# A change to a kernel

A Trainium2 kernel in raw Bass. Each change is traced through the code before it is run; then its result is given, and at the end why.

## The inputs

The reference program's inputs, by name, type and shape:

~~~text
L0_attn_x: float32 [8, 256, 128]
L0_attn_W_w: float32 [3072, 128]
L0_attn_W_b: float32 [3072]
L0_attn_out_w: float32 [128, 1024]
L0_attn_out_b: float32 [128]
L0_ffn_weight: float32 [128, 128]
L1_attn_in_proj_w: float32 [4, 512, 128]
L1_attn_conv_w: float32 [4, 256, 1, 4]
L1_attn_conv_b: float32 [4, 256]
L1_attn_x_proj_w: float32 [4, 40, 256]
L1_attn_dt_proj_w: float32 [4, 256, 8]
L1_attn_dt_proj_b: float32 [4, 256]
L1_attn_A_log: float32 [4, 256, 16]
L1_attn_D_skip: float32 [4, 256]
L1_attn_out_proj_w: float32 [4, 128, 256]
L1_attn_ln_w: float32 [4, 128]
L1_attn_ln_b: float32 [4, 128]
L1_attn_fnorm_w: float32 [128]
L1_attn_fnorm_b: float32 [128]
L1_ffn_router_w: float32 [16, 128]
L1_ffn_router_bias: float32 [16]
L1_ffn_up_proj: float32 [16, 128, 64]
L1_ffn_gate_proj: float32 [16, 128, 64]
L1_ffn_down_proj: float32 [16, 64, 128]
L1_ffn_sh_gate: float32 [128, 128]
L1_ffn_sh_up: float32 [128, 128]
L1_ffn_sh_down: float32 [128, 128]
L2_attn_wq_lin: float32 [128, 128]
L2_attn_bq_lin: float32 [128]
L2_attn_wk_lin: float32 [128, 128]
L2_attn_bk_lin: float32 [128]
L2_attn_wv_lin: float32 [128, 128]
L2_attn_bv_lin: float32 [128]
L2_attn_wq_loc: float32 [128, 128]
L2_attn_bq_loc: float32 [128]
L2_attn_wk_loc: float32 [128, 128]
L2_attn_bk_loc: float32 [128]
L2_attn_wv_loc: float32 [128, 128]
L2_attn_bv_loc: float32 [128]
L2_attn_wo: float32 [128, 128]
L2_attn_bo: float32 [128]
L2_attn_wg1: float32 [384, 128]
L2_attn_bg1: float32 [128]
L2_attn_wg2: float32 [128, 128]
L2_attn_bg2: float32 [128]
L2_attn_rel_bias: float32 [129, 16]
L2_attn_ln_g: float32 [128]
L2_attn_ln_b: float32 [128]
L2_ffn_router_w: float32 [128, 16]
L2_ffn_router_b: float32 [16]
L2_ffn_w1: float32 [16, 128, 256]
L2_ffn_b1: float32 [16, 256]
L2_ffn_w2: float32 [16, 256, 128]
L2_ffn_b2: float32 [16, 128]
L3_attn_Wqg: float32 [128, 1280]
L3_attn_Wkv: float32 [128, 1280]
L3_attn_Wout: float32 [1024, 128]
L3_ffn_qweights: int32 [6, 128, 128]
L3_ffn_scales: float32 [6, 128, 8]
L3_ffn_biases: float32 [6, 128]
L3_ffn_lora_a: float32 [6, 32, 128]
L3_ffn_lora_b: float32 [6, 128, 32]
L3_ffn_ln_gamma: float32 [3, 128]
L3_ffn_ln_beta: float32 [3, 128]
~~~

## The kernel

This version passes the check below. Parts that the changes do not touch are left out, as marked.

~~~python
from contextlib import ExitStack
import numpy as np
import concourse.bass as bass
from concourse import mybir
F32 = mybir.dt.float32
BF16 = mybir.dt.bfloat16
I32 = mybir.dt.int32
U32 = mybir.dt.uint32
ALU = mybir.AluOpType
ACT = mybir.ActivationFunctionType
AX_X = mybir.AxisListType.X
P = 128
B, S = 8, 256
# ... lines 14 to 51 left out
    K.live_sems = []
# ... lines 53 to 56 left out
def chain(eng, sem):
    count = [0]
    eng.sem_clear(sem)
    def link(ins):
        count[0] += 1
        ins.then_inc(sem, 1)
        eng.wait_ge(sem, count[0])
# ... lines 64 to 73 left out
def norm_vector(K, N, dve, link, src, n, before=None):
# ... lines 75 to 99 left out
def norm_pool(K, N, pool, n):
    pool.wait_ge(N.stats, n + 1)
    pool.sem_inc(N.pool, 1)
    pool.tensor_scalar(N.rs[:, :], N.mv[:, :, 1], EPS, None, ALU.add).then_inc(N.pool, 1)
    pool.wait_ge(N.pool, 2 * (n + 1))
    pool.tensor_tensor(N.rs[:, :], N.rs[:, :], K.neg_half[:, 0:TS], ALU.pow).then_inc(N.rstd, 1)
# ... lines 106 to 113 left out
        K.scope = scope
# ... lines 115 to 215 left out
def over_sequences(eng, slot, slots, tail):
    def main(now, last, nxt):
        for i in range(slots):
            slot(i, now, last, nxt)
    main((0, 0), None, (1, 1))
    with eng.Fori(0, (B - 2) // 2) as pair:
        for d in (1, 2):
            main((pair * 2 + d, d % 2), (pair * 2 + (d - 1), 1 - d % 2), (pair * 2 + (d + 1), 1 - d % 2))
    main((B - 1, 1), (B - 2, 0), None)
    for i in range(tail):
        slot(i, None, (B - 1, 1), None)
# ... lines 227 to 229 left out
def stage_softmax_attention(K, tag):
    nc = K.nc
    H, DH = 16, 64
    G = H // 2
    with ExitStack() as scope:
        K.scope = scope
        sb = K.sb
        N = Norm(K, tag)
# ... lines 238 to 255 left out
        TAIL = ADD + 1
        v_of = {G - 1: 0, 0: 1, 1: 2, 2: 3}
        v_part = lambda n: (n % 2, n // 2)
        with nc.Block() as block:
            K.start_loads(block, tag)
            @block.vector
            def _(dve):
# ... lines 263 to 277 left out
                def prepare(i, s, q):
                    xs = lambda j: K.x[:, bass.ds(s * W + j * P, P)]
                    if i == STATS:
                        link = chain(dve, link_s)
                        for j in range(TS):
                            k = dve.bn_stats(N.bn[:, j, :], xs(j))
                        link(k)
                        for j in range(TS):
                            k = dve.bn_aggr(N.mv[:, j, :], N.bn[:, j, :])
                        k.then_inc(N.stats, 1)
                    if i == APPLY:
                        dve.wait_ge(N.rstd, s + 1)
                        for j in range(TS):
                            k = dve.tensor_scalar(N.out[:, j * P:(j + 1) * P], xs(j), N.mv[:, j, 0:1],
                                                  N.rs[:, j:j + 1], ALU.subtract, ALU.mult)
                        k.then_inc(N.xn, 1)
                    if i == XT:
                        dve.wait_ge(N.xt, s + 1)
                        dve.tensor_copy(xnt[:, q, :], K.ps[7][:, 0:W]).then_inc(xnt_ready, 1)
                    if i == G - 1:
                        values(s, q, 0)
                def slot(i, now, last, nxt):
# ... lines 300 to 326 left out
                    if nxt:
                        prepare(i, *nxt)
# ... lines 329 to 339 left out
                for i in range(G):
                    prepare(i, 0, 0)
                queries_keys(0, 0)
                over_sequences(dve, slot, G, TAIL)
            @block.gpsimd
            def _(pool):
                with pool.Fori(0, B) as s:
                    norm_pool(K, N, pool, s)
            @block.scalar
            def _(act):
                act.sem_inc(exp_ready, 2)
                act.sem_inc(pt_ready, 2)
                def slot(i, now, last, nxt):
                    if now:
                        for h in (2 * i, 2 * i + 1):
                            g = now[0] * H + h
                            act.wait_ge(max_ready, g + 1)
                            act.wait_ge(pt_ps, g + 1)
                            for t in range(TS):
                                k = act.activation(probs[:, h % 4, t, :], K.ps[2 + h % 2][:, t * S:(t + 1) * S],
                                                   ACT.Exp, bias=nmax[:, h, t:t + 1],
                                                   accum_out=rsum[:, h, t:t + 1])
                            k.then_inc(exp_ready, 1)
                    at = lagged(i, 1, G, now, last)
                    if at:
                        s, q, p = at
                        act.wait_ge(av_ps, s * G + p + 1)
                        for h in (2 * p, 2 * p + 1):
                            act.wait_ge(pt_ps, s * H + h + 5)
                            act.activation(probst[:, h % 4, :, :], K.ps[4 + h % 2][:, :], ACT.Copy).then_inc(pt_ready, 1)
                over_sequences(act, slot, G, 1)
            @block.tensor
            def _(pe):
# ... lines 373 to 390 left out
                def slot(i, now, last, nxt):
# ... lines 392 to 455 left out
                over_sequences(pe, slot, G, TAIL)
# ... lines 457 to 591 left out
def stage_gated_experts(K, tag):
    nc = K.nc
    G = E // 2
    NG = G + 1
    NP = B // 2
    with ExitStack() as scope:
        K.scope = scope
# ... lines 599 to 605 left out
        (gate_ps, up_ps, silu_ready, gated_ready, hid_ready, own_ps, down_done, yt_ready, y_ps, added) = make_sems(
            K, tag, "gate_product up_product silu_ready gated_ready hidden_ready own_spread down_issued yt_ready "
# ... lines 608 to 616 left out
        with nc.Block() as block:
# ... lines 618 to 637 left out
            def _(dve):
# ... lines 639 to 643 left out
                for p in range(NP + 1):
                    for e in range(NG):
                        g = p * NG + e
                        if p < NP:
                            dve.wait_ge(silu_ready, g + 1)
# ... lines 649 to 691 left out
            def _(act):
# ... lines 693 to 696 left out
                for p in range(NP + 1):
                    for e in range(NG):
                        g = p * NG + e
                        if p < NP:
# ... lines 701 to 703 left out
                            act.activation(silu[:, g % 2, :], gate_bank(g)[:, :], ACT.Silu).then_inc(silu_ready, 1)
# ... lines 705 to 714 left out
            def _(pe):
                pe.wait_ge(K.loaded["m1"], 16)
                STEPS = {2: "xt", 3: "logits", 6: "combt"}
                def gate_up(g):
                    p, e = divmod(g, NG)
                    if g >= 2:
                        pe.wait_ge(silu_ready, g - 1)
# ... lines 722 to 771 left out
        K.scope = scope
# ... lines 773 to 911 left out
        K.scope = scope
# ... lines 913 to 938 left out
def state_space_layers(K, tag, m):
# ... lines 940 to 950 left out
    with ExitStack() as scope:
        K.scope = scope
        N = Norm(K, tag)
# ... lines 954 to 965 left out
        def over_units(eng, slot, tail):
            at = lambda l, s, q: (l, s, q) if s < B else (l + 1, s - B, q) if l + 1 < L else None
            def main(l, s, q, last):
                for i in range(NP):
                    slot(i, (l, s, q), last, at(l, s + 1, 1 - q) if isinstance(s, int) else (l, s + 1, 1 - q),
                         at(l, s + 2, q) if isinstance(s, int) else (l, s + 2, q))
            for l in range(L):
                main(l, 0, 0, (l - 1, B - 1, 1) if l > 0 else None)
                with eng.Fori(0, 2) as pair:
                    for d in (1, 2):
                        main(l, pair * 2 + d, d % 2, (l, pair * 2 + (d - 1), 1 - d % 2))
                for s in range(5, B):
                    main(l, s, s % 2, (l, s - 1, 1 - s % 2))
            for i in range(tail):
                slot(i, None, (L - 1, B - 1, 1), None, None)
        def before_units(prepare):
            for i in range(NP):
                prepare(i, None, (0, 0, 0))
            for i in range(NP):
                prepare(i, (0, 0, 0), (0, 1, 1))
# ... lines 986 to 990 left out
        with nc.Block() as block:
# ... lines 992 to 1007 left out
            def _(dve):
# ... lines 1009 to 1036 left out
                def prepare(i, nxt, after):
                    if after and i == 2:
                        l, s, q = after
                        a = s + l * B
                        xs = lambda t: xm[:, bass.ds(s * W + t * P, P)]
                        link = chain(dve, dve_s)
                        if nxt:
                            dve.wait_ge(bias_ready, a)
                        if l > 0:
                            dve.wait_ge(done, a - B + 3)
                        else:
                            dve.wait_ge(xm_ready, s + 1)
                        for t in range(TS):
                            k = dve.bn_stats(N.bn[:, t, :], xs(t))
                        link(k)
                        for t in range(TS):
                            k = dve.bn_aggr(N.mv[:, t, :], N.bn[:, t, :])
                        k.then_inc(N.stats, 1)
                    if nxt and i == 4:
                        l, s, q = nxt
                        b = s + l * B
                        dve.wait_ge(dt_sum, b + 1)
                        dve.wait_ge(relu_ready, b + 1)
                        dve.tensor_tensor(flat(dt[:, q, :, :]), K.ps[7][:, :], flat(vw[:, :, :]), ALU.add).then_inc(dt_ready, 1)
# ... lines 1061 to 1068 left out
                def slot(i, now, last, nxt, after):
# ... lines 1070 to 1091 left out
                    prepare(i, nxt, after)
# ... lines 1093 to 1097 left out
                def prepare_first(i, nxt, after):
                    prepare(i, nxt, after)
# ... lines 1100 to 1107 left out
                over_units(dve, slot, 3)
            @block.gpsimd
            def _(pool):
# ... lines 1111 to 1115 left out
                def prepare(i, nxt, after):
                    if after and i == 3:
                        if nxt:
                            pool.wait_ge(N.xn, after[1] + after[0] * B)
                        a = after[1] + after[0] * B
                        pool.wait_ge(N.stats, a + 1)
                        pool.sem_inc(N.pool, 1)
                        pool.tensor_scalar(nb[:, :], N.mv[:, :, 0], -1.0, None, ALU.mult).then_inc(mean_ready, 1)
                        pool.tensor_scalar(N.rs[:, :], N.mv[:, :, 1], EPS, None, ALU.add).then_inc(N.pool, 1)
                        pool.wait_ge(N.pool, 2 * (a + 1))
                        pool.tensor_tensor(N.rs[:, :], N.rs[:, :], K.neg_half[:, 0:TS], ALU.pow).then_inc(N.rstd, 1)
                        pool.wait_ge(mean_ready, a + 1)
                        pool.wait_ge(N.rstd, a + 1)
                        pool.tensor_tensor(nb[:, :], nb[:, :], N.rs[:, :], ALU.mult).then_inc(bias_ready, 1)
                    if nxt and i == 5:
                        l, s, q = nxt
                        b = s + l * B
                        pool.wait_ge(dt_ready, b + 1)
                        pool.tensor_tensor(du[:, q, :, :], dt[:, q, :, :], xc[:, q, :, :], ALU.mult).then_inc(dus_ready, 1)
                def slot(i, now, last, nxt, after):
                    at = lagged(i, 1, NP, now, last)
                    if at:
                        l, s, q, j = at
                        u = s + l * B
                        g = u * NP + j
                        pool.wait_ge(loaded[j // 2], u * 16 + 16)
                        if not (isinstance(u, int) and g < 4):
                            pool.wait_ge(sum_done, g - 3)
                        pool.wait_ge(h_ready, g + 3)
                        pool.tensor_tensor(hc[:, j % 4, :, :, :], h[:, j % 4, :, :, :], c_rows(j),
                                           ALU.mult).then_inc(hc_ready, 1)
                    if now and i + 2 in BY_POOL:
                        l, s, q = now
                        u = s + l * B
                        g = u * NP + i + 2
                        pool.wait_ge(dus_ready, u + 1)
                        pool.wait_ge(loaded[(i + 2) // 2], u * 16 + 16)
                        if not (isinstance(u, int) and g < 4):
                            pool.wait_ge(h_ready, g - 1)
                        pool.tensor_tensor(dbu[:, (i + 2) % 4, :, :, :], both(du[:, q, :, :]), b_rows(i + 2),
                                           ALU.mult).then_inc(dbu_pool, 1)
                    prepare(i, nxt, after)
                    if not now and i == 0:
                        route_gpsimd(K, ahead, pool, 0)
                before_units(prepare)
                over_units(pool, slot, 1)
            @block.scalar
            def _(act):
                def prepare(i, nxt, after):
# ... lines 1165 to 1172 left out
                    if nxt and i == 1:
                        act.wait_ge(dt_ps, b + 1)
                        act.activation(flat(va[:, :, :]), K.ps[7][:, :], ACT.Abs).then_inc(abs_ready, 1)
                        act.wait_ge(abs_ready, b + 1)
                        act.activation(ve[:, :, :], va[:, :, :], ACT.Exp, scale=-1.0).then_inc(exp_ready, 1)
                    if nxt and i == 2:
                        act.wait_ge(exp_ready, b + 1)
                        act.activation(vu[:, :, :], ve[:, :, :], ACT.Identity, bias=K.ones[:, 0:1]).then_inc(plus_ready, 1)
                        act.wait_ge(plus_ready, b + 1)
                        act.activation(va[:, :, :], vu[:, :, :], ACT.Identity, bias=K.ones[:, 0:1],
                                       scale=-1.0).then_inc(part_ready, 1)
# ... lines 1184 to 1190 stand in the diff
                        act.wait_ge(bias_ready, a + 1)
                        if nxt:
                            act.wait_ge(N.xt, a)
                        for t in range(TS):
                            k = act.activation(N.out[:, t * P:(t + 1) * P], xm[:, bass.ds(s * W + t * P, P)], ACT.Identity,
                                               bias=nb[:, t:t + 1], scale=N.rs[:, t:t + 1])
                        k.then_inc(N.xn, 1)
                    if after and i == 5:
                        act.wait_ge(N.xt, a + 1)
                        act.activation(xpad[:, q, KC - 1:KC - 1 + S], K.ps[7][:, 0:S], ACT.Identity,
                                       bias=f(l, "lnb"), scale=f(l, "lnw")).then_inc(xn_ready, 1)
                    if after and i == 7:
# ... lines 1203 to 1226 left out
                def slot(i, now, last, nxt, after):
                    if now:
                        l, s, q = now
                        u = s + l * B
                        if i + 1 < NP:
                            decays(l, u, q, i + 1)
                        elif nxt:
                            act.wait_ge(dt_ready, u + 2)
                            input_scale(u + 1, 1 - q)
                            decays(nxt[0], u + 1, 1 - q, 0)
                    if last and i == 4:
                        l, s, q = last
                        act.wait_ge(out_ps, s + l * B + 1)
                        res = K.x if l + 1 == L else xm
                        act.activation(res[:, bass.ds(s * W, W)], y_bank(q)[:, 0:W], ACT.Copy).then_inc(done, 1)
                    prepare(i, nxt, after)
                    if not now and i == 3:
                        route_scalar(K, ahead, act, 0, "xnt")
# ... lines 1245 to 1249 left out
                before_units(prepare)
# ... lines 1251 to 1254 left out
                over_units(act, slot, 5)
            @block.tensor
            def _(pe):
                def prepare(i, nxt, after):
# ... lines 1259 to 1273 left out
                    if after and i == 5:
                        a = after[1] + after[0] * B
# ... lines 1276 to 1284 left out
                    if after and i == 6:
                        l, s, q = after
# ... lines 1287 to 1302 left out
                def slot(i, now, last, nxt, after):
                    prepare(i, nxt, after)
# ... lines 1305 to 1335 left out
                def prepare_all(i, nxt, after):
                    prepare(i, nxt, after)
# ... lines 1338 to 1341 left out
                over_units(pe, slot, 4)
def stage_window_linear_attention(K, tag):
    nc = K.nc
    H, DH = 16, 8
    G = H // 4
# ... lines 1347 to 1354 left out
    with ExitStack() as scope:
        K.scope = scope
        sb = K.sb
        N = Norm(K, f"{tag}_a")
# ... lines 1359 to 1407 left out
        TAIL = 15
        BY_DVE = tuple(h for h in range(H) if h % 8 in (1, 4, 6))
        BY_ACT = tuple(h for h in range(H) if h not in BY_DVE)
        def wait_copied(eng, s, h):
# ... lines 1412 to 1415 left out
            for heads, sem in ((BY_DVE, pt_dve), (BY_ACT, pt_act)):
                if h in heads:
                    eng.wait_ge(sem, s * len(heads) + heads.index(h) + 1)
        ahead = K.ahead
        with nc.Block() as block:
            K.start_loads(block, tag)
            @block.vector
            def _(dve):
# ... lines 1424 to 1443 left out
                def prepare(i, s, q):
# ... lines 1445 to 1471 left out
                def slot(i, now, last, nxt):
# ... lines 1473 to 1512 left out
                    if nxt:
                        prepare(i, *nxt)
# ... lines 1515 to 1526 left out
                for i in range(H):
                    if i == 11:
                        dve.wait_ge(va_clear, 1)
                    prepare(i, 0, 0)
# ... lines 1531 to 1533 left out
                over_sequences(dve, slot, H, TAIL)
            @block.gpsimd
            def _(pool):
# ... lines 1537 to 1542 left out
                def prepare(i, s, q):
                    if i == 2:
                        norm_pool(K, N, pool, s)
# ... lines 1546 to 1568 left out
                def slot(i, now, last, nxt):
                    if last and i == 7:
                        s, q = last
                        pool.wait_ge(lwt_ready, s + 1)
                        pool.tensor_tensor(diff[:, :], lwt[:, 0, :], lwt[:, 1, :], ALU.subtract).then_inc(diff_ready, 1)
                    if last and i == 11:
                        s, q = last
                        link = chain(pool, pool_s)
                        pool.wait_ge(gate_ready, s + 1)
                        pool.sem_inc(pool_hold, 1)
                        link(pool.tensor_scalar(gd[:, :], gate[:, :], 1.0, 0.5, ALU.add, ALU.mult))
                        pool.wait_ge(diff_ready, s + 1)
                        link(pool.tensor_tensor(gd[:, :], gd[:, :], diff[:, :], ALU.mult))
                        pool.tensor_tensor(ot[:, :], gd[:, :], lwt[:, 1, :], ALU.add).then_inc(ot_ready, 1)
                    if nxt:
                        prepare(i, *nxt)
                    if now and not nxt and i == 3:
                        route_gpsimd(K, ahead, pool, 0)
# ... lines 1587 to 1604 left out
                for i in range(H):
                    prepare(i, 0, 0)
                    if i == 4:
                        constants()
                over_sequences(pool, slot, H, TAIL)
            @block.scalar
            def _(act):
                act.wait_ge(K.loaded["a2"], 16)
                act.wait_ge(blocks_made, 2)
                def prepare(i, s, q):
                    if i == 8:
                        act.wait_ge(M.xt, s + 1)
                        act.activation(ht[:, q, :], K.ps[7][:, 0:W], ACT.Identity, bias=f("lnb"),
                                       scale=f("lng")).then_inc(ht_ready, 1)
                    if i == 11:
                        act.wait_ge(qm_ready, s + 1)
                        act.activation(qexp[:, :], qexp[:, :], ACT.Exp).then_inc(qexp_ready, 1)
                    if i == 14:
                        act.wait_ge(kmin_ready, s + 1)
                        act.activation(kexp[:, :, :], kexp[:, :, :], ACT.Exp).then_inc(kexp_ready, 1)
                        act.wait_ge(qk_ps, s + 1)
                        act.activation(qc[:, q, :], K.ps[7][:, 0:S], ACT.Identity, bias=bqs[:, :], scale=SCALE)
                    if i in (14, 15):
                        for g in ((0,), (1, 2, 3))[i - 14]:
                            act.activation(km[:, q, g, :], K.ps[7][:, S:2 * S], ACT.Identity, bias=bkm[:, g:g + 1],
                                           scale=rows_of[:, g:g + 1]).then_inc(qk_ready, 1)
                def slot(i, now, last, nxt):
# ... lines 1632 to 1661 left out
                    if nxt:
                        prepare(i, *nxt)
# ... lines 1664 to 1669 left out
                for i in range(H):
                    prepare(i, 0, 0)
                act.wait_ge(pr_clear, 1)
                over_sequences(act, slot, H, TAIL)
            @block.tensor
            def _(pe):
# ... lines 1676 to 1678 left out
                def prepare(i, s, q):
                    hj = lambda j: ht[:, q, j * P:(j + 1) * P]
                    if i == 8:
                        norm_tensor(K, M, pe, s, K.ps[7])
                    if i == 10:
                        pe.wait_ge(ht_ready, s + 1)
                        pe.matmul(K.ps[7][:, 0:S], f("wql"), ht[:, q, :], start=True, stop=True).then_inc(ql_ps, 1)
                    if i == 11:
                        pe.wait_ge(qm_ready, s + 1)
                        pe.matmul(K.ps[7][:, 0:3 * P], hj(0), wkv, start=True, stop=True).then_inc(kv_ps, 1)
                    if i == 12:
                        pe.wait_ge(kv_ready, s * 2 + 1)
                        pe.matmul(K.ps[7][:, 0:3 * P], hj(1), wkv, start=True, stop=True).then_inc(kv_ps, 1)
                    if i == 14:
                        pe.wait_ge(kv_ready, s * 2 + 2)
                        pe.matmul(K.ps[7][:, 0:S], f("wqc"), ht[:, q, :], start=True, stop=True)
                        pe.matmul(K.ps[7][:, S:2 * S], f("wkc"), ht[:, q, :], start=True, stop=True).then_inc(qk_ps, 1)
                def slot(i, now, last, nxt):
# ... lines 1697 to 1724 left out
                    if nxt:
# ... lines 1726 to 1729 left out
                        prepare(i, *nxt)
# ... lines 1731 to 1807 left out
                for i in range(H):
                    prepare(i, 0, 0)
                over_sequences(pe, slot, H, TAIL)
# ... lines 1811 to 1813 left out
    N = NB * NP
    with ExitStack() as scope:
        K.scope = scope
# ... lines 1817 to 2032 left out
def stage_squared_relu_attention(K, tag):
    nc = K.nc
    H, DK, DV = 16, 16, 64
    G = 4
    TINY = 1e-24
    with ExitStack() as scope:
        K.scope = scope
        sb = K.sb
        N = Norm(K, tag)
# ... lines 2042 to 2072 left out
        (dve_s, pool_s, rows_made, xnt_ready, qk_ps, qk_sq, qk_sb, nrm_ps, nrm_read, v_ps, v_sq, v_sb, v_summed, guarded, nv_ready,
         nkv_ready, roots, scale_ready, g_ps, silu_ready, g_ready, sc_ps, rel_act, rel_dve, at_ready, o_ps, o_sq, og_ready,
         on_ps, oroot, n_ready, inverse_n, th_ready, fac_ready, fac_ps, outt_ready, y_ps, done) = make_sems(
            K, tag, "dve_chain pool_chain row_masks xnt_ready qk_product qk_squares qk_ready norm_product norm_read v_product "
                    "v_squares v_ready v_squares_summed sums_guarded v_norm_ready kv_norm_ready roots_ready scale_ready "
                    "gate_product silu_ready gate_ready scores_product relu_by_scalar relu_by_vector attention_ready "
                    "out_product out_squares out_gated_ready out_norm_product out_root_ready n_ready n_inverse tanh_ready "
                    "factor_ready factor_spread outt_ready y_product seq_done")
        f = lambda n: field(K, "a3", n)
        FACTOR_BANK = (4, 6, 6, 7)
        GATES = {12: 0, 13: 1, 14: 2, 15: 3}
        TAIL = 16
        VALUE_PRODUCTS = {4: 0, 6: 1, 8: 2, 10: 3}
        VALUES = {5: 0, 6: 1, 8: 2, 10: 3}
        VALUE_SUMS = {7: 0, 8: 1, 9: 2, 11: 3}
# ... lines 2088 to 2093 stand in the diff
            def _(dve):
                dve.sem_inc(o_ps, 4)
# ... lines 2096 to 2104 stand in the diff
                        link(k)
# ... lines 2106 to 2112 stand in the diff
                        for j in range(TS):
                            k = dve.scalar_tensor_tensor(N.out[:, j * P:(j + 1) * P], xs(j), N.mv[:, j, 0:1],
# ... lines 2115 to 2121 stand in the diff
                        c = i - 3
                        bank = K.ps[qk_bank[c]]
                        dve.wait_ge(qk_sq, s * 2 + c + 1)
                        dve.tensor_copy(q2[:, q, c, :], bank[:, 0:S])
                        for a in range(2):
                            k = dve.tensor_scalar(km[:, q, 2 * c + a, :], bank[:, S:2 * S], half[:, a:a + 1], None, ALU.mult)
                        k.then_inc(qk_sb, 1)
                    if i == 8:
                        dve.wait_ge(nrm_ps, s + 1)
                        dve.tensor_scalar(rqg[:, q, :], K.ps[6][:, S:2 * S], TINY, None, ALU.max)
                        dve.tensor_copy(ss[:, 0, :, :], K.ps[6][:, 0:32].rearrange("p (t h) -> p t h",
                                                                                   t=TS)).then_inc(nrm_read, 1)
                    if i in VALUES:
# ... lines 2135 to 2137 left out
                        dve.tensor_copy(v[:, q, j, c * 512:(c + 1) * 512], K.ps[7][:, :]).then_inc(v_sb, 1)
                    if i in VALUE_SUMS:
                        n = VALUE_SUMS[i]
                        j, c = n // 2, n % 2
                        dve.wait_ge(v_sq, s * 4 + n + 1)
                        dve.tensor_reduce(ss[:, 1, j, c * 8:(c + 1) * 8], heads(vsq[:, n % 2, :], 8), AX_X,
                                          ALU.add).then_inc(v_summed, 1)
                    if i == 11:
                        dve.wait_ge(nrm_read, s + 1)
                        dve.wait_ge(v_summed, s * 4 + 4)
                        dve.tensor_scalar(ssc[:, :, :, :], ss[:, :, :, :], TINY, None, ALU.max).then_inc(guarded, 1)
                    if i == 12:
                        dve.wait_ge(nv_ready, s + 1)
                        dve.tensor_tensor(nkv[:, :, :], ssc[:, 0, :, :], nv[:, :, :], ALU.mult).then_inc(nkv_ready, 1)
                        dve.reciprocal(rq[:, q, :], rqg[:, q, :])
# ... lines 2153 to 2159 stand in the diff
                        dve.wait_ge(at_ready, s * H + i + 1)
                        for j in range(TS):
                            k = dve.tensor_scalar(rel[:, i % 4, j, :], K.ps[i % 4][:, j * S:(j + 1) * S],
                                                  scl[:, q, j, i:i + 1], 0.0, ALU.mult, ALU.max)
                        k.then_inc(rel_dve, 1)
                    if last and i == 15:
                        s, q = last
                        dve.wait_ge(y_ps, s + 1)
                        xs = K.x[:, bass.ds(s * W, W)]
                        dve.tensor_tensor(xs, K.ps[5][:, 0:W], xs, ALU.add).then_inc(done, 1)
                    at_ = lagged(i, 7, H, now, last)
                    if at_ and at_[2] % 4 == 0:
                        s, q, h = at_
                        g = h // 4
                        dve.wait_ge(o_sq, s * G + g + 1)
                        dve.wait_ge(g_ready, s + 1)
                        dve.tensor_tensor(og[:, q, g, :], K.ps[4 + g % 2][:, :], gt[:, q, g, :],
# ... lines 2177 to 2182 stand in the diff
                        dve.wait_ge(oroot, s + 1)
                        dve.tensor_tensor(n2[:, :], onn[:, :], rq[:, q, :], ALU.mult).then_inc(n_ready, 1)
                        link(dve.scalar_tensor_tensor(nmaxed[:, :], rqg[:, q, :], 1e-12, onn[:, :], ALU.mult, ALU.max))
                    if last and i == 7:
                        s, q = last
                        dve.reciprocal(ninv[:, :], nmaxed[:, :]).then_inc(inverse_n, 1)
                        dve.wait_ge(th_ready, s + 1)
                        dve.wait_ge(inverse_n, s + 1)
                        dve.tensor_tensor(fac[:, :], th[:, :], ninv[:, :], ALU.mult).then_inc(fac_ready, 1)
                    if last and 9 <= i < 13:
                        s, q = last
                        g = i - 9
                        dve.wait_ge(fac_ps, s * G + g + 1)
                        if g == 0 and not (isinstance(s, int) and s == 0):
# ... lines 2197 to 2205 stand in the diff
                link = chain(pool, pool_s)
                link(pool.memset(eighth[:, :], 1.0))
                cols = eighth[:, :].rearrange("p (a r) -> p a r", a=2)
                link(pool.affine_select(out=cols, in_=cols, compare_op=ALU.is_ge, fill=0.0, base=0,
                                        pattern=[[-16, 2], [-32, 4]], channel_multiplier=1))
                pool.affine_select(out=cols, in_=cols, compare_op=ALU.is_ge, fill=0.0, base=15,
                                   pattern=[[16, 2], [32, 4]], channel_multiplier=-1).then_inc(rows_made, 1)
                def selections():
                    pool.memset(to_rows[:, :, :], 0.0)
                    pool.memset(head_ones[:, :, :], 0.0)
                    link(pool.memset(from_rows[:, :, :], 0.0))
                    for c in range(2):
# ... lines 2218 to 2223 left out
                    k.then_inc(rows_made, 1)
                    for a in range(2):
                        pair = head_ones[:, a, 2 * a:2 * a + 2]
                        link(pool.memset(pair, 1.0))
                        link(pool.affine_select(out=pair, in_=pair, compare_op=ALU.is_ge, fill=0.0, base=0,
                                                pattern=[[-64, 2]], channel_multiplier=1))
                        pool.affine_select(out=pair, in_=pair, compare_op=ALU.is_ge, fill=0.0, base=63,
                                           pattern=[[64, 2]], channel_multiplier=-1)
                    for n in range(8):
                        dims = from_rows[:, n, :].rearrange("p (e d) -> p e d", e=2)
                        k = pool.affine_select(out=dims, in_=dims, compare_op=ALU.not_equal, fill=1.0,
# ... lines 2235 to 2243 stand in the diff
                        pool.wait_ge(o_ps, s * H + i + 1)
# ... lines 2245 to 2252 stand in the diff
                def prepare(i, s, q):
                    if i == 3:
                        for c in range(2):
                            act.wait_ge(qk_ps, s * 2 + c + 1)
                            act.activation(sq[:, c, :], K.ps[qk_bank[c]][:, :], ACT.Square).then_inc(qk_sq, 1)
                    if i in VALUES:
                        n = VALUES[i]
                        act.wait_ge(v_sb, s * 4 + n + 1)
                        if n >= 2:
                            act.wait_ge(v_summed, s * 4 + n - 1)
                        act.activation(vsq[:, n % 2, :], v[:, q, n // 2, (n % 2) * 512:(n % 2 + 1) * 512],
                                       ACT.Square).then_inc(v_sq, 1)
                    if i == 11:
                        act.wait_ge(guarded, s + 1)
                        act.activation(nv[:, :, :], ssc[:, 1, :, :], ACT.Sqrt).then_inc(nv_ready, 1)
                    if i == 12:
                        act.wait_ge(nkv_ready, s + 1)
                        act.activation(rkv[:, :, :], nkv[:, :, :], ACT.Sqrt).then_inc(roots, 1)
                    if i in (12, 13, 14, 15):
                        n = i - 12
                        act.wait_ge(g_ps, s * 4 + n + 1)
                        act.activation(gt[:, q, n, :], K.ps[6 + n % 2][:, :], ACT.Silu).then_inc(silu_ready, 1)
# ... lines 2275 to 2281 stand in the diff
                            act.wait_ge(scale_ready, s + 1)
                        act.wait_ge(sc_ps, s * G + i // 4 + 1)
                        act.wait_ge(at_ready, s * H + i + 1)
                        for j in range(TS):
                            k = act.activation(rel[:, i % 4, j, :], K.ps[i % 4][:, j * S:(j + 1) * S], ACT.Relu,
                                               scale=scl[:, q, j, i:i + 1])
                        k.then_inc(rel_act, 1)
                    at_ = lagged(i, 6, H, now, last)
                    if at_ and at_[2] % 4 == 0:
                        s, q, h = at_
                        g = h // 4
                        act.wait_ge(o_ps, s * H + h + 8)
                        if g == 0 and not (isinstance(s, int) and s == 0):
                            act.wait_ge(on_ps, s)
                        act.activation(osq[:, g, :], K.ps[4 + g % 2][:, :], ACT.Square).then_inc(o_sq, 1)
                    if last and i == 5:
                        s, q = last
                        act.wait_ge(on_ps, s + 1)
                        act.activation(onn[:, :], K.ps[5][:, 0:S], ACT.Sqrt).then_inc(oroot, 1)
                    if last and i == 6:
                        s, q = last
                        act.wait_ge(n_ready, s + 1)
                        act.activation(th[:, :], n2[:, :], ACT.Tanh).then_inc(th_ready, 1)
                    if nxt:
# ... lines 2306 to 2312 stand in the diff
                pe.wait_ge(K.loaded["a3"], 16)
# ... lines 2314 to 2324 stand in the diff
                            pe.matmul(bank[:, 0:S], f("wq")[:, c * P:(c + 1) * P], xnt[:, :], start=True, stop=True)
                            pe.matmul(bank[:, S:2 * S], f("wk")[:, c * P:(c + 1) * P], xnt[:, :],
                                      start=True, stop=True).then_inc(qk_ps, 1)
                    if i in VALUE_PRODUCTS:
                        n = VALUE_PRODUCTS[i]
                        j, c = n // 2, n % 2
                        if n == 0:
                            pe.wait_ge(qk_sb, s * 2 + 1)
                        else:
                            pe.wait_ge(v_sb, s * 4 + n)
                        pe.matmul(K.ps[7][:, :], xnt[:, j * P:(j + 1) * P], f("wv")[:, c * 512:(c + 1) * 512],
# ... lines 2336 to 2348 left out
                    if i in GATES:
                        n = GATES[i]
                        if n < 2:
                            pe.wait_ge(v_sb, s * 4 + 4)
                            pe.wait_ge(nrm_read, s + 1)
                            if not (isinstance(s, int) and s < 2):
                                pe.wait_ge(outt_ready, s * G - 5 + n)
                        else:
                            pe.wait_ge(silu_ready, s * 4 + n - 1)
                        for b in range(2):
                            k = pe.matmul(K.ps[6 + n % 2][:, b * S:(b + 1) * S], f("wg")[:, (2 * n + b) * P:(2 * n + b + 1) * P],
                                          xnt[:, :], start=True, stop=True)
                        k.then_inc(g_ps, 1)
                def spread_factor(s, g):
                    for b in range(2):
# ... lines 2364 to 2370 stand in the diff
                        if g == 0:
                            pe.wait_ge(scale_ready, s + 1)
                        if not (isinstance(s, int) and s == 0 and g == 0):
                            pe.wait_ge(rel_act, s * (H // 2) + 2 * g)
                            pe.wait_ge(rel_dve, s * (H // 2) + 2 * g)
                        for j in range(TS):
                            for r in range(4):
                                k = pe.matmul(K.ps[r][:, j * S:(j + 1) * S],
                                              km[32 * r:32 * r + 32, q, g, j * P:(j + 1) * P],
                                              q2[32 * r:32 * r + 32, q, g // 2, :], start=True, stop=True)
                        k.then_inc(sc_ps, 1)
                    if last and i == 4:
                        s, q = last
                        pe.wait_ge(rows_made, 3)
                        pe.wait_ge(o_sq, s * G + G)
                        pe.wait_ge(og_ready, s * G + G + 2)
                        for a in range(2):
                            for r in range(4):
                                k = pe.matmul(K.ps[5][32 * r:32 * r + 32, 0:S], head_ones[:, a, :],
# ... lines 2390 to 2413 stand in the diff
                    if at_ and at_[2] % 2 == 1:
                        s, q, h = at_
                        g, b = h // 4, h % 4 // 2
                        later = not (isinstance(s, int) and s == 0)
                        pe.wait_ge(at_ready, s * H + h + 5)
                        if b == 0:
                            pe.wait_ge(og_ready, s * G + g + 1)
                            if g == 1 and later:
                                pe.wait_ge(oroot, s)
                            if g == 2 and later:
                                pe.wait_ge(outt_ready, s * G - 3)
                            if g == 3 and later:
                                pe.wait_ge(done, s)
                        for j in range(TS):
                            for e in range(2):
                                k = pe.matmul(K.ps[4 + g % 2][64 * e:64 * e + 64, b * S:(b + 1) * S],
# ... lines 2430 to 2435 stand in the diff
                        if now:
                            pe.wait_ge(og_ready, now[0] * G + 4)
                        for t in range(TS):
                            for c in range(8):
                                k = pe.matmul(K.ps[5][:, t * P:(t + 1) * P], outt[:, c, t * P:(t + 1) * P],
                                              f("wo")[:, c * P:(c + 1) * P], start=(c == 0), stop=(c == 7))
# ... lines 2442 to 2448 stand in the diff
    "m2a": (stage_gelu_experts,), "at2": (stage_window_linear_attention,), "m2b": (stage_gelu_experts,),
    "f3a": (stage_quantised_ffn,), "at3": (stage_squared_relu_attention,), "f3b": (stage_quantised_ffn,),
}
REGION = {"a0": "r0", "mb": "r0", "a2": "r0", "a3": "r0", "m1": "r1", "m2": "r2", "f3": "r3"}
ROUTED = {"m1a": 2, "m1b": 2, "m2a": 4, "m2b": 4}
LOAD_AT = {"m1": "at0", "f3": "at0", "mb": "m1a", "m2": "m1b", "a2": "m1b", "a3": "f3a"}
def build(nc, aps, out, stages=tuple(STAGES)):
    K = Core()
    K.nc = nc
    needs = {"f0a": "a0", "at0": "a0", "f0b": "a0", "m1a": "m1", "mam": "mb", "m1b": "m1", "m2a": "m2",
             "at2": "a2", "m2b": "m2", "f3a": "f3", "at3": "a3", "f3b": "f3"}
    used = [p for p in PACKS if p in {needs[s] for s in stages}]
    with ExitStack() as ctx:
        K.sem_scope = ctx.enter_context(ExitStack())
        K.live_sems = []
        K.scope = ctx
        K.sb = lambda name, shape, dt=F32: K.scope.enter_context(nc.sbuf_tensor(name, shape, dt))
        K.psum = ctx.enter_context(nc.psum_tensor("banks", [P, 8 * 512], F32))
        K.ps = [K.psum[:, i * 512:(i + 1) * 512] for i in range(8)]
        K.x = K.sb("x", [P, B * W])
        K.ident = K.sb("identity", [P, P])
        K.neg_half = K.sb("neg_half", [P, 8])
        K.neg_one = K.sb("neg_one", [P, 1])
        K.ones = K.sb("ones", [P, P])
        K.iota16 = K.sb("iota16", [P, E])
        K.qw = K.sb("qweights", [P, 6 * P], I32)
        K.f3_w = K.sb("f3_weights", [P, 6 * P])
        K.f3_b = K.sb("f3_bias", [P, 6])
# ... lines 2477 to 2481 left out
        K.pack = {p: region[REGION[p]] for p in used}
        K.loaded = {p: ctx.enter_context(nc.semaphore(f"loaded_{p}")) for p in (*used, "ffn")}
        K.loaded_x = [ctx.enter_context(nc.semaphore(f"loaded_x{n}")) for n in range(2)]
        K.loaded_q, K.consts_ready, K.const_chain, K.stored = (
            ctx.enter_context(nc.semaphore(n)) for n in
            ("loaded_q", "consts_ready", "const_chain", "stored"))
        K.N_CONST = 1
# ... lines 2489 to 2497 left out
        K.start_loads = start_loads
# ... lines 2499 to 2517 left out
        K.late_consts = late_consts
        buffers = router_buffers(K)
        K.ahead = None
# ... lines 2521 to 2609 left out
~~~

## The check

Each version is built for the chip and then run in the instruction-level simulator with its race detector on. The run must end, and the outputs must be finite and agree with the reference within bounds. A version can fail by a data race, a semaphore race, a deadlock, NaN or inf, wrong values, a read of memory that it has not written, or a refusal by the build. The simulator fills memory that was never written with NaN and refuses most reads of bytes that still belong to an earlier tile.

## Change 1, to the kernel above

~~~diff
--- before.py
+++ after.py
@@ -1184,7 +1184,7 @@
                         act.activation(flat(vw[:, :, :]), K.ps[7][:, :], ACT.Relu).then_inc(relu_ready, 1)
                     if nxt and i == 3:
                         act.activation(vl[:, :, :], vu[:, :, :], ACT.Ln).then_inc(ln_ready, 1)
-                    if after:
+                    if after is not None:
                         l, s, q = after
                         a = s + l * B
                     if after and i == 4:
@@ -2088,6 +2088,20 @@
         qk_bank = (7, 6)
         heads = lambda ap, n: ap.rearrange("p (h d) -> p h d", h=n)
         rel_done = lambda h: (rel_act, rel_dve)[h % 2]
+        def over_rounds(eng, slot, tail):
+            def main(now, last, nxt, after):
+                for i in range(H):
+                    slot(i, now, last, nxt, after)
+            main((0, 0), None, (1, 1), 2)
+            with eng.Fori(0, 2) as pair:
+                for d in (1, 2):
+                    main((pair * 2 + d, d % 2), (pair * 2 + (d - 1), 1 - d % 2), (pair * 2 + (d + 1), 1 - d % 2),
+                         pair * 2 + (d + 2))
+            main((5, 1), (4, 0), (6, 0), 7)
+            main((6, 0), (5, 1), (7, 1), None)
+            main((7, 1), (6, 0), None, None)
+            for i in range(tail):
+                slot(i, None, (7, 1), None, None)
         with nc.Block() as block:
             K.start_loads(block, tag)
             @block.vector
@@ -2096,9 +2110,9 @@
                 link = chain(dve, dve_s)
                 dve.wait_ge(rows_made, 1)
                 link(dve.tensor_reduce(half[:, :], eighth[:, :].rearrange("p (a r) -> p a r", a=2), AX_X, ALU.add))
-                def prepare(i, s, q):
+                def normalise(i, s):
                     xs = lambda j: K.x[:, bass.ds(s * W + j * P, P)]
-                    if i == 0:
+                    if i == 13:
                         link = chain(dve, dve_s)
                         for j in range(TS):
                             k = dve.bn_stats(N.bn[:, j, :], xs(j))
@@ -2106,7 +2120,7 @@
                         for j in range(TS):
                             k = dve.bn_aggr(N.mv[:, j, :], N.bn[:, j, :])
                         k.then_inc(N.stats, 1)
-                    if i == 1:
+                    if i == 15:
                         dve.wait_ge(N.rstd, s + 1)
                         if not (isinstance(s, int) and s == 0):
                             dve.wait_ge(N.xt, s)
@@ -2115,7 +2129,8 @@
                                                          N.rs[:, j:j + 1].broadcast_to([P, P]),
                                                          ALU.subtract, ALU.mult)
                         k.then_inc(N.xn, 1)
-                    if i == 2:
+                def prepare(i, s, q):
+                    if i == 1:
                         dve.wait_ge(N.xt, s + 1)
                         dve.tensor_copy(xnt[:, :], K.ps[6][:, 0:W]).then_inc(xnt_ready, 1)
                     if i in (3, 4):
@@ -2153,7 +2168,7 @@
                     if i == 13:
                         dve.wait_ge(roots, s + 1)
                         dve.reciprocal(scl[:, q, :, :], rkv[:, :, :]).then_inc(scale_ready, 1)
-                def slot(i, now, last, nxt):
+                def slot(i, now, last, nxt, after):
                     if now and i % 2 == 1:
                         s, q = now
                         dve.wait_ge(sc_ps, s * G + i // 4 + 1)
@@ -2177,6 +2192,8 @@
                                           ALU.mult).then_inc(og_ready, 1)
                     if nxt:
                         prepare(i, *nxt)
+                    if after is not None:
+                        normalise(i, after)
                     if last and i == 5:
                         s, q = last
                         link = chain(dve, dve_s)
@@ -2197,9 +2214,12 @@
                             dve.wait_ge(y_ps, s)
                         dve.tensor_tensor(outt[:, 2 * g:2 * g + 2, :].rearrange("p c t -> p (c t)"), og[:, q, g, :],
                                           K.ps[FACTOR_BANK[g]][:, :], ALU.mult).then_inc(outt_ready, 1)
+                normalise(13, 0)
+                normalise(15, 0)
                 for i in range(H):
                     prepare(i, 0, 0)
-                over_sequences(dve, slot, H, TAIL)
+                    normalise(i, 1)
+                over_rounds(dve, slot, TAIL)
             @block.gpsimd
             def _(pool):
                 pool.sem_inc(at_ready, 4)
@@ -2235,9 +2255,9 @@
                                                base=-(32 * (n % 4) + 2 * (n // 4)), pattern=[[-1, 2], [0, DV]],
                                                channel_multiplier=1)
                     k.then_inc(rows_made, 1)
-                def slot(i, now, last, nxt):
-                    if nxt and i == 0:
-                        norm_pool(K, N, pool, nxt[0])
+                def slot(i, now, last, nxt, after):
+                    if after is not None and i == 14:
+                        norm_pool(K, N, pool, after)
                     if now:
                         s, q = now
                         pool.wait_ge(rel_done(i), s * (H // 2) + i // 2 + 1)
@@ -2245,8 +2265,9 @@
                         pool.tensor_tensor(at[:, i % 4, :, :], rel[:, i % 4, :, :], rel[:, i % 4, :, :],
                                            ALU.mult).then_inc(at_ready, 1)
                 norm_pool(K, N, pool, 0)
+                norm_pool(K, N, pool, 1)
                 selections()
-                over_sequences(pool, slot, H, 0)
+                over_rounds(pool, slot, 0)
             @block.scalar
             def _(act):
                 act.sem_inc(og_ready, 2)
@@ -2275,7 +2296,7 @@
                     if i == 15:
                         act.wait_ge(silu_ready, s * 4 + 4)
                         act.activation(gt[:, q, :, :], gt[:, q, :, :], ACT.Tanh).then_inc(g_ready, 1)
-                def slot(i, now, last, nxt):
+                def slot(i, now, last, nxt, after):
                     if now and i % 2 == 0:
                         s, q = now
                         if i == 0:
@@ -2306,7 +2327,7 @@
                         prepare(i, *nxt)
                 for i in range(H):
                     prepare(i, 0, 0)
-                over_sequences(act, slot, H, TAIL)
+                over_rounds(act, slot, TAIL)
             @block.tensor
             def _(pe):
                 pe.wait_ge(K.consts_ready, K.N_CONST)
@@ -2314,11 +2335,11 @@
                 pe.wait_ge(rows_made, 1)
                 def prepare(i, s, q):
                     first = isinstance(s, int) and s == 0
-                    if i == 2:
+                    if i == 1:
                         if not first:
                             pe.wait_ge(silu_ready, s * 4)
                         norm_tensor(K, N, pe, s, K.ps[6])
-                    if i == 3:
+                    if i == 2:
                         pe.wait_ge(xnt_ready, s + 1)
                         for c in range(2):
                             bank = K.ps[qk_bank[c]]
@@ -2364,7 +2385,7 @@
                         k = pe.matmul(K.ps[FACTOR_BANK[g]][:, b * S:(b + 1) * S], from_rows[:, 2 * g + b, :], fac[:, :],
                                       start=True, stop=True)
                     k.then_inc(fac_ps, 1)
-                def slot(i, now, last, nxt):
+                def slot(i, now, last, nxt, after):
                     if now and i % 4 == 0:
                         s, q = now
                         g = i // 4
@@ -2390,24 +2411,6 @@
                                               osq[:, 2 * a + r // 2, (r % 2) * S:(r % 2 + 1) * S],
                                               start=(a == 0), stop=(a == 1))
                         k.then_inc(on_ps, 1)
-                    if last and i == 9:
-                        s, q = last
-                        pe.wait_ge(fac_ready, s + 1)
-                        if now:
-                            pe.wait_ge(og_ready, now[0] * G + 3)
-                        spread_factor(s, 0)
-                        if nxt:
-                            pe.wait_ge(nrm_read, nxt[0] + 1)
-                        else:
-                            pe.wait_ge(silu_ready, B * 4)
-                        spread_factor(s, 1)
-                    if last and i == 11:
-                        s, q = last
-                        pe.wait_ge(outt_ready, s * G + 2)
-                        spread_factor(s, 2)
-                        if nxt:
-                            pe.wait_ge(v_sb, nxt[0] * 4 + 4)
-                        spread_factor(s, 3)
                     if nxt:
                         prepare(i, *nxt)
                     at_ = lagged(i, 2, H, now, last)
@@ -2430,6 +2433,24 @@
                                               v[:, q, j, (h - 1 + e) * DV:(h + e) * DV], at[:, (h - 1 + e) % 4, j, :],
                                               start=(j == 0), stop=(j == TS - 1))
                         k.then_inc(o_ps, 2)
+                    if last and i == 9:
+                        s, q = last
+                        pe.wait_ge(fac_ready, s + 1)
+                        if now:
+                            pe.wait_ge(og_ready, now[0] * G + 3)
+                        spread_factor(s, 0)
+                        if nxt:
+                            pe.wait_ge(nrm_read, nxt[0] + 1)
+                        else:
+                            pe.wait_ge(silu_ready, B * 4)
+                        spread_factor(s, 1)
+                    if last and i == 11:
+                        s, q = last
+                        pe.wait_ge(outt_ready, s * G + 2)
+                        spread_factor(s, 2)
+                        if nxt:
+                            pe.wait_ge(v_sb, nxt[0] * 4 + 4)
+                        spread_factor(s, 3)
                     if last and i == 13:
                         s, q = last
                         pe.wait_ge(outt_ready, s * G + 4)
@@ -2442,7 +2463,7 @@
                         k.then_inc(y_ps, 1)
                 for i in range(H):
                     prepare(i, 0, 0)
-                over_sequences(pe, slot, H, TAIL)
+                over_rounds(pe, slot, TAIL)
 STAGES = {
     "f0a": (stage_signed_ffn,), "at0": (stage_softmax_attention,), "f0b": (stage_signed_ffn,),
     "m1a": (stage_gated_experts,), "mam": (stage_state_space,), "m1b": (stage_gated_experts,),
~~~

### Trace

1. Hunks in order.
- 1184: `if after:` becomes `if after is not None:` in the scalar `prepare` of the state-space stage.
- 2088: `over_rounds` is added, with an `after` index two sequences ahead.
- 2096, 2106: vector statistics move into `normalise(i, s)` at i == 13. They touch `N.bn`, `N.mv`, `N.stats`.
- 2106, 2115: the apply moves to i == 15 (`N.out`, `N.xn`); the `xnt` copy out of bank 6 moves from 2 to 1.
- 2153, 2177, 2197: the vector slot calls `normalise(i, after)`. The prologue calls `normalise(13, 0)`, `normalise(15, 0)`, then `normalise(i, 1)` after each `prepare(i, 0, 0)`.
- 2235, 2245: the pool slot runs `norm_pool` for `after` at i == 14. The pool prologue gains `norm_pool(K, N, pool, 1)` before `selections()`.
- 2275, 2306: scalar slot signature and driver.
- 2314: tensor transposes (bank 6) move from 2 to 1, q/k products (banks 7, 6) from 3 to 2.
- 2364 to 2442: `spread_factor` blocks move behind the output products (banks 4, 6, 6, 7); driver changed.

2. The `after` test. In the state-space stage `after` is a tuple or None, and a three-element tuple is truthy, so nothing changes there. In the attention stage it is an integer from 2 to 7 or None, again tested with `is not None`.

3. `over_rounds` trips. Round 0 has now 0, nxt 1, after 2. Fori pair 0 gives rounds 1, 2 with after 3, 4. Pair 1 gives rounds 3, 4 with after 5, 6. Then round 5 has after 7, round 6 nxt 7 and no after, round 7 neither. Normalisations cover 0, 1 (prologue) and 2..7. Parities match d % 2. The counts close.

4. Is `N.mv` or `N.rs` overwritten too early? Statistics for a run at i == 13 of the round in which nxt = a-1, and that round's i == 1 ran `dve.wait_ge(N.xt, s + 1)`, here N.xt >= a. The transposes of a-1 follow its apply, whose reads of `N.mv` and `N.rs` are then complete. Pool writes `N.rs` for a only after `pool.wait_ge(N.stats, n + 1)`, issued behind that wait. In the prologue `prepare(1, 0, 0)` waits N.xt >= 1 before statistics of 1. `N.out` is guarded by `dve.wait_ge(N.xt, s)` in the apply. These close.

5. Is `xnt` overwritten while the gate products read it? The tensor engine at i == 1 waits `silu_ready >= s * 4`, so all four gate products of s-1 have finished and been read before the transposes, and the copy waits for those transposes. That wait also frees banks 6 and 7 for the q/k products at i == 2; those additionally wait `xnt_ready`, so the copy has emptied bank 6.

6. Do the moved spreads collide? At i == 9 the lagged head is 7, group 1, bank 5; spread 0 uses bank 4 after `og_ready >= now*4 + 3`, which with the initial 2 means group 0 is evacuated. At i == 11 the lagged head is 9, group 2, bank 4. It waits `outt_ready >= s * G - 3`, i.e. group 0's factor of the last sequence has been read. Spreads 2 and 3 then use banks 6 and 7. The reader for that wait is the vector slot at i == 9, fed by spread 0 issued at i == 9. No cycle results.

7. Steady-state pool: at slot 14 it waits N.stats for after, issued by the vector queue at slot 13. That slot needs `at_ready >= s*16 + 14`, i.e. ten heads squared after the initial 4, already behind on the pool queue. The apply at slot 15 needs rstd from pool slot 14. Closed.

8. Pool prologue. The order is now `norm_pool(K, N, pool, 0)`, `norm_pool(K, N, pool, 1)`, `selections()`. The second call starts with `pool.wait_ge(N.stats, n + 1)`, here N.stats >= 2. Who makes the second increment? `normalise(13, 1)` on the vector queue, which stands behind `prepare(0..13, 0, 0)`. So pool cannot begin `selections()` until the vector engine has passed prologue slot 13.

9. Does the vector engine need anything from `selections()` before slot 13? At i == 8 it waits `dve.wait_ge(nrm_ps, s + 1)` and reads `K.ps[6][:, S:2 * S]` into `rqg` and `K.ps[6][:, 0:32]` into `ss`. `nrm_ps` is the norm product. Its matmul lies in lines 2336 to 2348, left out.
What the printed lines show: `rqg` is combined with `onn`, whose rows use the 32 * r layout built with `head_ones`. So the squared q dims must be spread into that row layout by a selector. `selections()` fills three: `to_rows`, `head_ones`, `from_rows`. The last two are used by the root product and by `spread_factor`. `to_rows` is filled first, in `for c in range(2)` with its own `k.then_inc(rows_made, 1)`, which brings `rows_made` to 2. No printed consumer waits for 2: the tensor and vector starts wait 1, and the root product waits 3. The separate early increment points to the unseen norm product, the only product matching `to_rows` by name and two-chunk shape.

10. Following that: the tensor queue stops before the norm product of sequence 0 for `rows_made >= 2`, so `nrm_ps` stays 0. The vector queue stops at i == 8, so `N.stats` stays 1 and pool stays in `norm_pool(1)`. `rows_made` stays 1. The cycle is pool → vector → tensor → pool, with no other source of increments. Before the change pool waited only for statistics 0, which the vector engine produced in prologue slot 0, before any norm product. If the unseen product had no wait at all, it would read an unfilled `to_rows` instead.

11. Could `eighth` alone serve the norm product? It is eight columns wide and fits the 32-column token-by-head sums, but not the 128-row by S result read as `rqg`, which needs a stationary operand of 128 columns. That leaves `to_rows`. Its exact wait is unseen, but its bytes come from `selections()` either way.

12. Weighing. Buffer rotation, bank reuse and round counts close. The prologue `norm_pool(1)` ahead of `selections()` forms a cycle met on every schedule at sequence 0, resting on the inferred `to_rows` wait. A deadlock in the attention stage's prologue is the forecast; an unguarded read of the unfilled `to_rows` is the lesser alternative.

Verdict before the run: it deadlocks (chance of passing: 7 in 100).

### Result

The version deadlocked.

~~~text
DeadlockException: Deadlock detected!
simulate(): machine quiescent with 44 timeline(s) still parked — deadlock:
  core 0 I-20720: parked on SemWait { wait: SyncWait { sync_type: semaphore, id: 144, ant_name: Some("at3_norm_product"), wait_mode: sem_ge_imm, wait_value: Some(1), wait_reg: None }, receive_overhead_ns: 7 }
  core 0 I-21517: parked on SemWait { wait: SyncWait { sync_type: semaphore, id: 131, ant_name: Some("at3_ln_stats"), wait_mode: sem_ge_imm, wait_value: Some(2), wait_reg: None }, receive_overhead_ns: 8 }
  core 0 I-22014: parked on SemWait { wait: SyncWait { sync_type: semaphore, id: 115, ant_name: Some("at3_v_ready"), wait_mode: sem_ge_imm, wait_value: Some(3), wait_reg: None }, receive_overhead_ns: 4 }
  core 0 I-22580: parked on SemWait { wait: SyncWait { sync_type: semaphore, id: 139, ant_name: Some("at3_row_masks"), wait_mode: sem_ge_imm, wait_value: Some(2), wait_reg: None }, receive_overhead_ns: 29 }
[cut]
~~~

## Trying a fix

Step 10 found this cycle: `at3_norm_product` waits for 1, `at3_ln_stats` for 2 and `at3_row_masks` for 2, while `at3_v_ready` waits for 3 behind them. The message is cut. Pool must run `selections()` before waiting for statistics 1.

~~~diff
--- before.py
+++ after.py
@@ -2266,6 +2266,6 @@
                                            ALU.mult).then_inc(at_ready, 1)
                 norm_pool(K, N, pool, 0)
+                selections()
                 norm_pool(K, N, pool, 1)
-                selections()
                 over_rounds(pool, slot, 0)
             @block.scalar
~~~

Pool now fills the selectors after `norm_pool` 0, so `rows_made` reaches 3 with no wait for statistics 1. The vector engine can pass i == 8, make those statistics at 13 and find `rstd` 2 at 15. Pool's counts keep their order. The remaining risk is a fault hidden in later rounds, in the moved spreads or in an unseen norm product wait; the printed bank and buffer waits close, so passing is likely. Chance of passing: 87 in 100.

The patched version passed the check.

The run confirms that the prologue and later rounds complete and agree with the reference; the patched version was not run on a chip. The patch cures the fault: it gives up no part of the change, and statistics 1 still come in the prologue. By the waits shown, the call could also stand inside `selections()`, behind the increment that brings `rows_made` to 2; that placement was not run. The tensor queue's wait for 2 lies in left-out lines, so the try's cycle takes that link from the message.

## Why change 1 failed

The deciding rule comes from the code: a wait must not stand, on its own queue, ahead of work that its increment depends on. The old prologue asked only for statistics 0, made in vector slot 0 before any norm product.

A chip would hang too: the Trainium skill's hang page lists an unsatisfiable set of semaphore waits as a cause. Not run there.

The trace in hindsight. The forecast was right, and by the real cause. Steps 8 to 10 decided it, and they hold. Steps 9 to 11 rested on left-out lines, inferring the wait for 2 and the use of `to_rows`. The message confirms the wait for 2 but not which matrix the product reads. Step 11 gives a false ground: a 128-row result does not need a stationary operand of 128 columns, since the printed root product fills 128 rows of `K.ps[5]` by four products of 32 rows each. The forecast does not need that ground, because the wait for 2 alone closes the cycle. It also settles the doubt in steps 10 and 12: a wait was present, so the alternative of an unguarded read of `to_rows` falls away. The patched version leaves the rest of the change as it was, and its run raised no fault in what steps 3 to 7 cover.

To carry over. When a software-pipelining change adds a second prologue call that waits on another queue, list what still stands behind it on its own queue. Then check whether the awaited increment needs any of that work through the other engines.
